# Reassignment of tile pairs to the whole, Pool-split and DVE-split routes with new make and use orders, merged scratch writes in the feed, and later issue of the top-layer weight loads

A Trainium2 kernel in raw Bass, reviewed for correctness before it was run.

## The reference

~~~python
import numpy as np
import jax
import jax.numpy as jnp
def _softmax(x, axis=-1):
    return jax.nn.softmax(x, axis=axis)
def _gelu(x):
    return jax.nn.gelu(x, approximate=True)
def _silu(x):
    return jax.nn.silu(x)
def _sigmoid(x):
    return jax.nn.sigmoid(x)
def _layernorm(x, axis=-1, eps=1e-05):
    m = jnp.mean(x, axis=axis, keepdims=True)
    v = jnp.var(x, axis=axis, keepdims=True)
    return (x - m) / jnp.sqrt(v + eps)
def _scatter_add(tgt, idx, src, axis=0):
    return tgt.at[idx].add(src)
def _segment_sum(src, seg, n):
    return jax.ops.segment_sum(src, seg, n)
kernel_name = 'mk_dlrm_tower_d1_rec_r8_cfec8c'
def setup_inputs(seed: int=0):
    np.random.seed(seed)
    _w = jnp.asarray
    def _rec_inputs():
        import jax
        import jax.numpy as jnp
        _tk = jax.random.key(seed)
        dense_ctx = jax.random.normal(jax.random.fold_in(_tk, 190), (1024, 16), jnp.float32)
        ids = jnp.stack([jax.random.randint(jax.random.fold_in(_tk, 200 + f), (1024,), 0, v, jnp.int32) for f, v in enumerate([12500, 12500, 12500, 12500, 125000, 1000, 1000, 12500, 125000, 125000, 1250, 1000, 1250, 125000, 1000, 1000, 1250, 1000, 1000, 125000, 1250, 1250, 1250, 1250, 1000, 125000, 1250, 125000, 1250, 1250, 12500, 1000])], axis=1)
        tbl_0 = 0.05 * jax.random.normal(jax.random.fold_in(_tk, 500 + 0), (12500, 16), jnp.float32)
        tbl_1 = 0.05 * jax.random.normal(jax.random.fold_in(_tk, 500 + 1), (12500, 16), jnp.float32)
        tbl_2 = 0.05 * jax.random.normal(jax.random.fold_in(_tk, 500 + 2), (12500, 16), jnp.float32)
        tbl_3 = 0.05 * jax.random.normal(jax.random.fold_in(_tk, 500 + 3), (12500, 16), jnp.float32)
        tbl_4 = 0.05 * jax.random.normal(jax.random.fold_in(_tk, 500 + 4), (125000, 16), jnp.float32)
        tbl_5 = 0.05 * jax.random.normal(jax.random.fold_in(_tk, 500 + 5), (1000, 16), jnp.float32)
        tbl_6 = 0.05 * jax.random.normal(jax.random.fold_in(_tk, 500 + 6), (1000, 16), jnp.float32)
        tbl_7 = 0.05 * jax.random.normal(jax.random.fold_in(_tk, 500 + 7), (12500, 16), jnp.float32)
        tbl_8 = 0.05 * jax.random.normal(jax.random.fold_in(_tk, 500 + 8), (125000, 16), jnp.float32)
        tbl_9 = 0.05 * jax.random.normal(jax.random.fold_in(_tk, 500 + 9), (125000, 16), jnp.float32)
        tbl_10 = 0.05 * jax.random.normal(jax.random.fold_in(_tk, 500 + 10), (1250, 16), jnp.float32)
        tbl_11 = 0.05 * jax.random.normal(jax.random.fold_in(_tk, 500 + 11), (1000, 16), jnp.float32)
        tbl_12 = 0.05 * jax.random.normal(jax.random.fold_in(_tk, 500 + 12), (1250, 16), jnp.float32)
        tbl_13 = 0.05 * jax.random.normal(jax.random.fold_in(_tk, 500 + 13), (125000, 16), jnp.float32)
        tbl_14 = 0.05 * jax.random.normal(jax.random.fold_in(_tk, 500 + 14), (1000, 16), jnp.float32)
        tbl_15 = 0.05 * jax.random.normal(jax.random.fold_in(_tk, 500 + 15), (1000, 16), jnp.float32)
        tbl_16 = 0.05 * jax.random.normal(jax.random.fold_in(_tk, 500 + 16), (1250, 16), jnp.float32)
        tbl_17 = 0.05 * jax.random.normal(jax.random.fold_in(_tk, 500 + 17), (1000, 16), jnp.float32)
        tbl_18 = 0.05 * jax.random.normal(jax.random.fold_in(_tk, 500 + 18), (1000, 16), jnp.float32)
        tbl_19 = 0.05 * jax.random.normal(jax.random.fold_in(_tk, 500 + 19), (125000, 16), jnp.float32)
        tbl_20 = 0.05 * jax.random.normal(jax.random.fold_in(_tk, 500 + 20), (1250, 16), jnp.float32)
        tbl_21 = 0.05 * jax.random.normal(jax.random.fold_in(_tk, 500 + 21), (1250, 16), jnp.float32)
        tbl_22 = 0.05 * jax.random.normal(jax.random.fold_in(_tk, 500 + 22), (1250, 16), jnp.float32)
        tbl_23 = 0.05 * jax.random.normal(jax.random.fold_in(_tk, 500 + 23), (1250, 16), jnp.float32)
        tbl_24 = 0.05 * jax.random.normal(jax.random.fold_in(_tk, 500 + 24), (1000, 16), jnp.float32)
        tbl_25 = 0.05 * jax.random.normal(jax.random.fold_in(_tk, 500 + 25), (125000, 16), jnp.float32)
        tbl_26 = 0.05 * jax.random.normal(jax.random.fold_in(_tk, 500 + 26), (1250, 16), jnp.float32)
        tbl_27 = 0.05 * jax.random.normal(jax.random.fold_in(_tk, 500 + 27), (125000, 16), jnp.float32)
        tbl_28 = 0.05 * jax.random.normal(jax.random.fold_in(_tk, 500 + 28), (1250, 16), jnp.float32)
        tbl_29 = 0.05 * jax.random.normal(jax.random.fold_in(_tk, 500 + 29), (1250, 16), jnp.float32)
        tbl_30 = 0.05 * jax.random.normal(jax.random.fold_in(_tk, 500 + 30), (12500, 16), jnp.float32)
        tbl_31 = 0.05 * jax.random.normal(jax.random.fold_in(_tk, 500 + 31), (1000, 16), jnp.float32)
        _rk = jax.random.fold_in(_tk, 7)
        W_top1 = 0.0606339 * jax.random.normal(jax.random.fold_in(_tk, 801), (272, 512), jnp.float32)
        W_top2 = 0.0441942 * jax.random.normal(jax.random.fold_in(_tk, 802), (512, 256), jnp.float32)
        W_top3 = 0.0625 * jax.random.normal(jax.random.fold_in(_tk, 803), (256, 1), jnp.float32)
        b_top1 = jnp.zeros((512,), jnp.float32)
        b_top2 = jnp.zeros((256,), jnp.float32)
        return (dense_ctx, ids, tbl_0, tbl_1, tbl_2, tbl_3, tbl_4, tbl_5, tbl_6, tbl_7, tbl_8, tbl_9, tbl_10, tbl_11, tbl_12, tbl_13, tbl_14, tbl_15, tbl_16, tbl_17, tbl_18, tbl_19, tbl_20, tbl_21, tbl_22, tbl_23, tbl_24, tbl_25, tbl_26, tbl_27, tbl_28, tbl_29, tbl_30, tbl_31, W_top1, b_top1, W_top2, b_top2, W_top3)
    dense_ctx, ids, tbl_0, tbl_1, tbl_2, tbl_3, tbl_4, tbl_5, tbl_6, tbl_7, tbl_8, tbl_9, tbl_10, tbl_11, tbl_12, tbl_13, tbl_14, tbl_15, tbl_16, tbl_17, tbl_18, tbl_19, tbl_20, tbl_21, tbl_22, tbl_23, tbl_24, tbl_25, tbl_26, tbl_27, tbl_28, tbl_29, tbl_30, tbl_31, W_top1, b_top1, W_top2, b_top2, W_top3 = _rec_inputs()
    def _L0_rec_setup():
        import jax, jax.numpy as jnp
        import numpy as np
        NUM_FIELDS = 32
        EMBED_DIM = 16
        BATCH = 512
        CROSS_SIZES = [128, 128, 128]
        def _cin_forward(x, Ws, bs):
            x0 = x
            h = x
            xs = []
            n_layers = len(Ws)
            for i in range(n_layers):
                B, F, E = x0.shape
                G = h.shape[1]
                z = (x0[:, :, None, :] * h[:, None, :, :]).reshape(B, F * G, E)
                y = jax.nn.relu(jnp.einsum('oc,bce->boe', Ws[i], z) + bs[i][None, :, None])
                if i != n_layers - 1:
                    half = y.shape[1] // 2
                    x_keep, h = (y[:, :half, :], y[:, half:, :])
                else:
                    x_keep, h = (y, y)
                xs.append(x_keep)
            return jnp.sum(jnp.concatenate(xs, axis=1), axis=2)
        key = jax.random.key(seed)
        ks = jax.random.split(key, 8)
        x = jax.random.normal(ks[0], (BATCH, NUM_FIELDS, EMBED_DIM), dtype=jnp.float32)
        prev = NUM_FIELDS
        inp = {'x': x}
        for i, cs in enumerate(CROSS_SIZES):
            in_ch = NUM_FIELDS * prev
            scale = 1.0 / np.sqrt(in_ch)
            inp[f'W{i}'] = jax.random.uniform(ks[1 + 2 * i], (cs, in_ch), dtype=jnp.float32, minval=-scale, maxval=scale)
            inp[f'b{i}'] = jax.random.uniform(ks[2 + 2 * i], (cs,), dtype=jnp.float32, minval=-scale, maxval=scale)
            prev = cs // 2
        return inp
    _L0_rec_all = _L0_rec_setup()
    _L0_rec_in = {k: v for k, v in _L0_rec_all.items() if k in ('W0', 'b0', 'W1', 'b1', 'W2', 'b2')}
    del _L0_rec_all
    return {'dense_ctx': dense_ctx, 'ids': ids, 'tbl_0': tbl_0, 'tbl_1': tbl_1, 'tbl_2': tbl_2, 'tbl_3': tbl_3, 'tbl_4': tbl_4, 'tbl_5': tbl_5, 'tbl_6': tbl_6, 'tbl_7': tbl_7, 'tbl_8': tbl_8, 'tbl_9': tbl_9, 'tbl_10': tbl_10, 'tbl_11': tbl_11, 'tbl_12': tbl_12, 'tbl_13': tbl_13, 'tbl_14': tbl_14, 'tbl_15': tbl_15, 'tbl_16': tbl_16, 'tbl_17': tbl_17, 'tbl_18': tbl_18, 'tbl_19': tbl_19, 'tbl_20': tbl_20, 'tbl_21': tbl_21, 'tbl_22': tbl_22, 'tbl_23': tbl_23, 'tbl_24': tbl_24, 'tbl_25': tbl_25, 'tbl_26': tbl_26, 'tbl_27': tbl_27, 'tbl_28': tbl_28, 'tbl_29': tbl_29, 'tbl_30': tbl_30, 'tbl_31': tbl_31, 'W_top1': W_top1, 'b_top1': b_top1, 'W_top2': W_top2, 'b_top2': b_top2, 'W_top3': W_top3, 'L0_rec_W0': _L0_rec_in['W0'], 'L0_rec_b0': _L0_rec_in['b0'], 'L0_rec_W1': _L0_rec_in['W1'], 'L0_rec_b1': _L0_rec_in['b1'], 'L0_rec_W2': _L0_rec_in['W2'], 'L0_rec_b2': _L0_rec_in['b2']}
def reference(dense_ctx, ids, tbl_0, tbl_1, tbl_2, tbl_3, tbl_4, tbl_5, tbl_6, tbl_7, tbl_8, tbl_9, tbl_10, tbl_11, tbl_12, tbl_13, tbl_14, tbl_15, tbl_16, tbl_17, tbl_18, tbl_19, tbl_20, tbl_21, tbl_22, tbl_23, tbl_24, tbl_25, tbl_26, tbl_27, tbl_28, tbl_29, tbl_30, tbl_31, W_top1, b_top1, W_top2, b_top2, W_top3, L0_rec_W0, L0_rec_b0, L0_rec_W1, L0_rec_b1, L0_rec_W2, L0_rec_b2):
    import jax
    import jax.numpy as jnp
    def _L0_rec_ref(x, W0, b0, W1, b1, W2, b2):
        import jax, jax.numpy as jnp
        import numpy as np
        NUM_FIELDS = 32
        EMBED_DIM = 16
        BATCH = 512
        CROSS_SIZES = [128, 128, 128]
        def _cin_forward(x, Ws, bs):
            x0 = x
            h = x
            xs = []
            n_layers = len(Ws)
            for i in range(n_layers):
                B, F, E = x0.shape
                G = h.shape[1]
                z = (x0[:, :, None, :] * h[:, None, :, :]).reshape(B, F * G, E)
                y = jax.nn.relu(jnp.einsum('oc,bce->boe', Ws[i], z) + bs[i][None, :, None])
                if i != n_layers - 1:
                    half = y.shape[1] // 2
                    x_keep, h = (y[:, :half, :], y[:, half:, :])
                else:
                    x_keep, h = (y, y)
                xs.append(x_keep)
            return jnp.sum(jnp.concatenate(xs, axis=1), axis=2)
        return _cin_forward(x, [W0, W1, W2], [b0, b1, b2])
    e = jnp.stack([tbl_0[ids[:, 0]], tbl_1[ids[:, 1]], tbl_2[ids[:, 2]], tbl_3[ids[:, 3]], tbl_4[ids[:, 4]], tbl_5[ids[:, 5]], tbl_6[ids[:, 6]], tbl_7[ids[:, 7]], tbl_8[ids[:, 8]], tbl_9[ids[:, 9]], tbl_10[ids[:, 10]], tbl_11[ids[:, 11]], tbl_12[ids[:, 12]], tbl_13[ids[:, 13]], tbl_14[ids[:, 14]], tbl_15[ids[:, 15]], tbl_16[ids[:, 16]], tbl_17[ids[:, 17]], tbl_18[ids[:, 18]], tbl_19[ids[:, 19]], tbl_20[ids[:, 20]], tbl_21[ids[:, 21]], tbl_22[ids[:, 22]], tbl_23[ids[:, 23]], tbl_24[ids[:, 24]], tbl_25[ids[:, 25]], tbl_26[ids[:, 26]], tbl_27[ids[:, 27]], tbl_28[ids[:, 28]], tbl_29[ids[:, 29]], tbl_30[ids[:, 30]], tbl_31[ids[:, 31]]], axis=1)
    z = _L0_rec_ref(e, L0_rec_W0, L0_rec_b0, L0_rec_W1, L0_rec_b1, L0_rec_W2, L0_rec_b2)
    z = z.reshape(z.shape[0], -1)
    h = jnp.concatenate([z, dense_ctx], axis=1)
    h = jnp.maximum(h @ W_top1 + b_top1, 0.0)
    h = jnp.maximum(h @ W_top2 + b_top2, 0.0)
    y = h @ W_top3
    return y
_drawn_inputs = setup_inputs
def setup_inputs(seed=0):
    import zlib
    import numpy as np
    out = dict(_drawn_inputs(seed))
    spreads = {'b_top1': (0.0, 0.35), 'b_top2': (0.0, 0.397)}
    factors = {'tbl_0': 8.0,
     'tbl_1': 8.0,
     'tbl_2': 8.0,
     'tbl_3': 8.0,
     'tbl_4': 8.0,
     'tbl_5': 8.0,
     'tbl_6': 8.0,
     'tbl_7': 8.0,
     'tbl_8': 8.0,
     'tbl_9': 8.0,
     'tbl_10': 8.0,
     'tbl_11': 8.0,
     'tbl_12': 8.0,
     'tbl_13': 8.0,
     'tbl_14': 8.0,
     'tbl_15': 8.0,
     'tbl_16': 8.0,
     'tbl_17': 8.0,
     'tbl_18': 8.0,
     'tbl_19': 8.0,
     'tbl_20': 8.0,
     'tbl_21': 8.0,
     'tbl_22': 8.0,
     'tbl_23': 8.0,
     'tbl_24': 8.0,
     'tbl_25': 8.0,
     'tbl_26': 8.0,
     'tbl_27': 8.0,
     'tbl_28': 8.0,
     'tbl_29': 8.0,
     'tbl_30': 8.0,
     'tbl_31': 8.0,
     'L0_rec_W0': 8.0,
     'L0_rec_W1': 8.0,
     'L0_rec_W2': 8.0,
     'L0_rec_b0': 4.772,
     'L0_rec_b1': 6.923,
     'L0_rec_b2': 7.269}
    for name, (base, spread) in spreads.items():
        noise = np.random.default_rng([zlib.crc32(name.encode()), seed]).standard_normal(out[name].shape)
        drawn = base * np.exp(spread * noise) if base else spread * noise
        out[name] = jnp.asarray(drawn.astype(out[name].dtype))
    for name, factor in factors.items():
        out[name] = (out[name] * factor).astype(out[name].dtype)
    return out
~~~

## The kernel before

This version passed the check below.

~~~python
import concourse.bass as bass
from concourse import mybir
from contextlib import ExitStack
FIELDS = 32
EMBED = 16
BATCH = 1024
MAPS = 128
HALF = MAPS // 2
GROUPS = 4
SAMPLES = 32
CHUNKS = BATCH // SAMPLES
COLS = SAMPLES * EMBED
PER_GROUP = SAMPLES // GROUPS
TILES = FIELDS * HALF // 128
BLOCK = 4
BLOCKS = TILES // BLOCK
PAIR = 2
PAIRS = TILES // PAIR
SHIFTS = [[0, 8, 12, 16], [8, 16, 20, 24], [4, 20, 24, 28], [12, 28, 0, 4]]
MID = BLOCK
MIDQ = FIELDS
MIDN = FIELDS // 2
ROWS = 2 * FIELDS
DENSE = 16
HID1, HID2 = 512, 256
TOP_LOADS = 7
KIND = ["P", "W", "D", "W", "P", "W", "D", "P"]
ORDER = {k: [g for g in range(PAIRS) if KIND[g] == k] for k in "WPD"}
MAKE = [0, 1, 2, 3, 4, ("low", 2), 5, 6, 7, ("low", 6)]
USE = [1, 3, 0, 2, 5, 4, 6, 7]
SPLIT = [g for g in range(PAIRS) if KIND[g] != "W"]
L0_PAIRS = 2
NW, NP, ND = (len(ORDER[k]) for k in "WPD")
WRING, PRING, DRING = 4, 3, 2
W_CHUNK = 2 * NW + L0_PAIRS
assert W_CHUNK % WRING == 0 and 2 * NP % PRING == 0 and 2 * ND % DRING == 0
def shift(k, quarter):
    return SHIFTS[quarter][k // BLOCK] + k % BLOCK
def is_last(c):
    return isinstance(c, int) and c == CHUNKS - 1
def whole0(c, g):
    return g if isinstance(c, int) and c == 0 else L0_PAIRS + W_CHUNK * (c - 1) + NW + g
def number(layer, c, g):
    kind, j = KIND[g], ORDER[KIND[g]].index(g)
    if kind == "W":
        before = 0 if layer == 1 else NW + (0 if is_last(c) else L0_PAIRS)
        return L0_PAIRS + W_CHUNK * c + before + j
    n = NP if kind == "P" else ND
    return 2 * n * c + (layer - 1) * n + j
def slot0(c, g):
    return (g if isinstance(c, int) and c == 0 else L0_PAIRS + NW + g) % WRING
def slot(layer, c, g):
    kind = KIND[g]
    at_zero = number(layer, CHUNKS - 1 if is_last(c) else 0, g)
    return at_zero % {"W": WRING, "P": PRING, "D": DRING}[kind]
def wait(eng, semaphore, count):
    if not (isinstance(count, int) and count < 1):
        eng.wait_ge(semaphore, count)
def dlrm_tower(nc, tables, ids, field_base, dense_t, w0a, w0b, w0ma, w0mb,
               w1_whole, w1_split, w2_whole, w2_split,
               bias0, bias1, bias2, wt1, bt1, wt2, bt2, wt3, out):
    fp32 = mybir.dt.float32
    fp32r = mybir.dt.float32r
    i32 = mybir.dt.int32
    ALU = mybir.AluOpType
    ACT = mybir.ActivationFunctionType
    AX = mybir.AxisListType
    ctx = ExitStack()
    with ctx:
        def sb(name, shape, dt=fp32):
            return ctx.enter_context(nc.sbuf_tensor(name, shape, dt))
        def sem(name):
            return ctx.enter_context(nc.semaphore(name))
        scratch = nc.dram_tensor("x_scratch", [CHUNKS, ROWS, COLS], fp32, kind="Internal")
        ids_sb = sb("ids_sb", [128, CHUNKS * PER_GROUP], i32)
        base_sb = sb("base_sb", [128, 1])
        rows_sb = sb("rows_sb", [128, CHUNKS * PER_GROUP], i32)
        rows_now = [sb(f"rows_now{s}", [128, PER_GROUP], i32) for s in range(2)]
        gathered = [sb(f"gathered{s}", [128, PER_GROUP * EMBED]) for s in range(2)]
        xsh = [sb(f"xsh{s}", [128, TILES, COLS]) for s in range(2)]
        xall = [sb(f"xall{s}", [128, COLS]) for s in range(2)]
        whole = [sb(f"whole{s}", [128, PAIR, COLS]) for s in range(WRING)]
        pfull = sb("pfull", [128, PRING, PAIR, COLS])
        phigh = [sb(f"phigh{s}", [128, PAIR, COLS], fp32r) for s in range(PRING)]
        plow = [sb(f"plow{s}", [128, PAIR, COLS], fp32r) for s in range(PRING)]
        dhigh = [sb(f"dhigh{s}", [128, PAIR, COLS], fp32r) for s in range(DRING)]
        dlow = [sb(f"dlow{s}", [128, PAIR, COLS], fp32r) for s in range(DRING)]
        zmid = sb("zmid", [128, COLS])
        kept01 = [sb(f"kept01{s}", [128, COLS]) for s in range(2)]
        kept2 = [sb(f"kept2{s}", [128, COLS]) for s in range(2)]
        pool01 = sb("pool01", [128, BATCH])
        pool2 = sb("pool2", [128, BATCH])
        w0ma_sb = sb("w0ma_sb", [128, MAPS])
        w0mb_sb = sb("w0mb_sb", [128, MAPS])
        w0 = sb("w0", [128, BLOCK, MAPS])
        w0m = sb("w0m", [128, MAPS])
        ww = {n: sb(f"w{n}_whole", [128, PAIR * NW, MAPS]) for n in (1, 2)}
        wh = {n: sb(f"w{n}_high", [128, PAIR * len(SPLIT), MAPS], fp32r) for n in (1, 2)}
        wl = {n: sb(f"w{n}_low", [128, PAIR * len(SPLIT), MAPS], fp32r) for n in (1, 2)}
        bias = [sb(f"bias{n}_sb", [128, 1]) for n in range(3)]
        wt1_sb = sb("wt1_sb", [128, 2, HID1])
        wt1d_sb = sb("wt1d_sb", [DENSE, HID1])
        dense_sb = sb("dense_sb", [DENSE, BATCH])
        bt1_sb = sb("bt1_sb", [128, HID1 // 128])
        wt2_sb = sb("wt2_sb", [128, HID1 // 128, HID2])
        bt2_sb = sb("bt2_sb", [128, HID2 // 128])
        wt3_sb = sb("wt3_sb", [128, HID2 // 128])
        hid1 = xsh[0][:, 0:HID1 // 128 * 2, :].rearrange("p (m h) n -> p m (h n)", h=2)
        hid2 = xsh[1][:, 0:HID2 // 128 * 2, :].rearrange("p (m h) n -> p m (h n)", h=2)
        flat = pfull[:, :, :, :].rearrange("p s t n -> p (s t n)")
        n_split = PAIR * len(SPLIT) * MAPS
        wraw = {n: flat[:, (n - 1) * n_split:n * n_split].rearrange("p (t m) -> p t m", m=MAPS)
                for n in (1, 2)}
        w0a_sb = whole[2][:, 0, :].rearrange("p (t m) -> p t m", m=MAPS)
        w0b_sb = whole[2][:, 1, :].rearrange("p (t m) -> p t m", m=MAPS)
        y_sb = whole[3][0:1, :, :].rearrange("p t n -> p (t n)")
        banks = ctx.enter_context(nc.psum_tensor("banks", [128, 8, COLS], fp32))
        y0, y1, y2 = (banks[:, n, :] for n in range(3))
        h1, h2 = (banks[:, n, :] for n in range(3, 5))
        xps = banks[:, 5, :]
        dfull = banks[:, 6:8, :]
        ids_loaded = sem("ids_loaded")
        rows_ready = sem("rows_ready")
        rows_staged = sem("rows_staged")
        gather_done = [sem(f"gather_done{s}") for s in range(2)]
        scratch_written = [sem(f"scratch_written{s}") for s in range(2)]
        xall_loaded = [sem(f"xall_loaded{s}") for s in range(2)]
        xsh_loaded = [[sem(f"xsh_loaded{s}_{b}") for b in range(BLOCKS)] for s in range(2)]
        w0_loaded = sem("w0_loaded")
        w12_loaded = sem("w12_loaded")
        bias_loaded = sem("bias_loaded")
        top_loaded = sem("top_loaded")
        w0_ready = sem("w0_ready")
        weights_staged = sem("weights_staged")
        high_weights = sem("high_weights")
        low_weights = sem("low_weights")
        xps_ready = sem("xps_ready")
        made = {k: sem(f"made_{k}") for k in "WPD"}
        high = {k: sem(f"high_{k}") for k in "PD"}
        low = {k: sem(f"low_{k}") for k in "PD"}
        used = {k: sem(f"used_{k}") for k in "WPD"}
        mid_ready = sem("mid_ready")
        y0_ready = sem("y0_ready")
        h1_ready = sem("h1_ready")
        h2_ready = sem("h2_ready")
        kept0_ready = sem("kept0_ready")
        kept1_ready = sem("kept1_ready")
        kept2_ready = sem("kept2_ready")
        pooled01 = sem("pooled01")
        pooled2 = sem("pooled2")
        hid1_psum = sem("hid1_psum")
        hid1_ready = sem("hid1_ready")
        hid2_psum = sem("hid2_psum")
        hid2_ready = sem("hid2_ready")
        y_psum = sem("y_psum")
        y_ready = sem("y_ready")
        y_stored = sem("y_stored")
        def shifted_rows(first, tiles):
            return bass.AP(tensor=scratch, offset=first * COLS,
                           ap=[[ROWS * COLS, CHUNKS], [COLS, FIELDS], [COLS, tiles], [1, COLS]])
        block = ctx.enter_context(nc.Block())
        def out_ready(eng, layer, c):
            g = USE[-1]
            eng.wait_ge(used[KIND[g]], number(layer, c, g) + 1)
        @block.sync
        def _(sp):
            sp.dma_start(ids_sb[:, :], ids).then_inc(ids_loaded, 16)
            sp.dma_start(base_sb[:, :], field_base).then_inc(ids_loaded, 16)
            def feed(c, s, i, first=False):
                sp.wait_ge(gather_done[s], 16 * PER_GROUP * (i + 1))
                for copy in range(2):
                    for j in range(GROUPS):
                        sp.dma_start(
                            scratch[c, copy * FIELDS:(copy + 1) * FIELDS,
                                    j * PER_GROUP * EMBED:(j + 1) * PER_GROUP * EMBED],
                            gathered[s][j * FIELDS:(j + 1) * FIELDS, :],
                        ).then_inc(scratch_written[s], 16)
                sp.wait_ge(scratch_written[s], 16 * 2 * GROUPS * (i + 1))
                for b in range(BLOCKS):
                    if not first:
                        g = b * BLOCK // PAIR + 1
                        sp.wait_ge(made[KIND[g]], number(2, c - 2, g) + 1)
                    for q in range(GROUPS):
                        sp.dma_start(
                            xsh[s][q * FIELDS:(q + 1) * FIELDS, b * BLOCK:(b + 1) * BLOCK, :],
                            shifted_rows(SHIFTS[q][b], BLOCK)[c],
                        ).then_inc(xsh_loaded[s][b], 16)
                    if b == 0:
                        for j in range(GROUPS):
                            sp.dma_start(xall[s][j * FIELDS:(j + 1) * FIELDS, :],
                                         scratch[c, 0:FIELDS, :]).then_inc(xall_loaded[s], 16)
            for s in range(2):
                feed(s, s, 0, first=True)
            with sp.Fori(1, CHUNKS // 2) as i:
                for s in range(2):
                    feed(2 * i + s, s, i)
            sp.wait_ge(y_ready, 2)
            sp.dma_start(out.rearrange("b one -> one b"), y_sb).then_inc(y_stored, 16)
            sp.wait_ge(y_stored, 16)
        @block.gpsimd
        def _(pool):
            def stage_rows(c, s):
                nc.gpsimd.tensor_copy(rows_now[s][:, :], rows_sb[:, bass.ds(c * PER_GROUP, PER_GROUP)]
                                      ).then_inc(rows_staged, 1)
                pool.wait_ge(rows_staged, 1)
                pool.sem_inc(rows_staged, -1)
            def gather(s, n):
                pool.indirect_dma_start(
                    out=gathered[s][:, n * EMBED:(n + 1) * EMBED], out_offset=None,
                    in_=tables,
                    in_offset=bass.IndirectOffsetOnAxis(ap=rows_now[s][:, n:n + 1], axis=0),
                ).then_inc(gather_done[s], 16)
            def take_low(layer, c, g):
                n, k = number(layer, c, g), slot(layer, c, g)
                pool.wait_ge(high["P"], n + 1)
                wait(pool, used["P"], n - PRING + 1)
                nc.gpsimd.tensor_tensor(plow[k][:, :, :], pfull[:, k, :, :], phigh[k][:, :, :],
                                        ALU.subtract).then_inc(low["P"], 1)
            half = PER_GROUP // 2
            share = [half * (j + 1) // NP - half * j // NP for j in range(NP)]
            def free_buffer(s, i):
                pool.wait_ge(scratch_written[s], 16 * 2 * GROUPS * (i + 1))
            def chunk(c, s, i):
                for layer, ahead, first in ((1, 2, half), (2, 3, 0)):
                    gathers = not (isinstance(c, int) and c + ahead >= CHUNKS)
                    to = s if ahead == 2 else 1 - s
                    if gathers and first == 0:
                        free_buffer(to, i + s)
                        stage_rows(c + ahead, to)
                    n = first
                    for j, g in enumerate(ORDER["P"]):
                        take_low(layer, c, g)
                        for _ in range(share[j] if gathers else 0):
                            gather(to, n)
                            n += 1
            pool.wait_ge(rows_ready, 1)
            for s in range(2):
                stage_rows(s, s)
                for n in range(PER_GROUP):
                    gather(s, n)
            free_buffer(0, 0)
            stage_rows(2, 0)
            for n in range(half):
                gather(0, n)
            for s in range(2):
                chunk(s, s, 0)
            with pool.Fori(1, CHUNKS // 2 - 2) as i:
                for s in range(2):
                    chunk(2 * i + s, s, i)
            for c in range(CHUNKS - 4, CHUNKS):
                chunk(c, c % 2, c // 2)
        @block.scalar
        def _(act):
            act.dma_start(w0a_sb, w0a).then_inc(w0_loaded, 16)
            act.dma_start(w0b_sb, w0b).then_inc(w0_loaded, 16)
            act.dma_start(w0ma_sb[MIDQ:MIDQ + MIDN, :], w0ma).then_inc(w0_loaded, 16)
            act.dma_start(w0mb_sb[MIDQ:MIDQ + MIDN, :], w0mb).then_inc(w0_loaded, 16)
            for n, b in enumerate((bias0, bias1, bias2)):
                act.dma_start(bias[n][:, :], b).then_inc(bias_loaded, 16)
            for n, w in ((1, w1_split), (2, w2_split)):
                act.dma_start(wraw[n], w).then_inc(weights_staged, 16)
            for n, w in ((1, w1_whole), (2, w2_whole)):
                act.dma_start(ww[n][:, :, :], w).then_inc(w12_loaded, 16)
            act.wait_ge(weights_staged, 2 * 16)
            for n in (1, 2):
                nc.scalar.copy(wh[n][:, :, :], wraw[n]).then_inc(high_weights, 1)
            top = [(wt1_sb[:, :, :], wt1[0:2 * 128, :].rearrange("(t p) n -> p t n", p=128)),
                   (wt1d_sb[:, :], wt1[2 * 128:2 * 128 + DENSE, :]),
                   (dense_sb[:, :], dense_t), (bt1_sb[:, :], bt1),
                   (wt2_sb[:, :, :], wt2.rearrange("(t p) n -> p t n", p=128)),
                   (bt2_sb[:, :], bt2), (wt3_sb[:, :], wt3)]
            act.wait_ge(bias_loaded, 3 * 16)
            def relu(dst, src, b):
                return nc.scalar.activation(dst, src, ACT.Relu, bias=b)
            def copy_x(c, s, i):
                act.wait_ge(xall_loaded[s], 16 * GROUPS * (i + 1))
                wait(act, mid_ready, c)
                nc.scalar.copy(xps, xall[s][:, :]).then_inc(xps_ready, 1)
            def take_high(layer, c, g):
                kind, n, k = KIND[g], number(layer, c, g), slot(layer, c, g)
                full = pfull[:, k, :, :] if kind == "P" else dfull
                act.wait_ge(made[kind], n + 1)
                wait(act, used[kind], n - (PRING if kind == "P" else DRING) + 1)
                nc.scalar.copy((phigh if kind == "P" else dhigh)[k][:, :, :], full
                               ).then_inc(high[kind], 1)
            def after_layer0(c, s):
                act.wait_ge(y0_ready, c + 1)
                if not (isinstance(c, int) and c == 0):
                    g = PAIRS - 1
                    act.wait_ge(made[KIND[g]], number(1, c - 1, g) + 1)
                relu(h1[0:HALF, :], y0[HALF:MAPS, :], bias[0][HALF:MAPS, :])
                relu(h1[HALF:MAPS, :], y0[HALF:MAPS, :], bias[0][HALF:MAPS, :]).then_inc(h1_ready, 1)
                wait(act, pooled01, c - 1)
                relu(kept01[s][0:HALF, :], y0[0:HALF, :], bias[0][0:HALF, :]).then_inc(kept0_ready, 1)
            def after_layer2(c, s):
                out_ready(act, 2, c)
                wait(act, pooled2, c - 1)
                relu(kept2[s][:, :], y2, bias[2][:, :]).then_inc(kept2_ready, 1)
            def chunk(c, s, i, first=False, last=False):
                for g in SPLIT[:2]:
                    take_high(1, c, g)
                if not first:
                    after_layer2(c - 1, 1 - s)
                if not last:
                    copy_x(c + 1, 1 - s, i + s)
                for g in SPLIT[2:]:
                    take_high(1, c, g)
                out_ready(act, 1, c)
                relu(h2[0:HALF, :], y1[0:HALF, :], bias[1][0:HALF, :])
                relu(h2[HALF:MAPS, :], y1[0:HALF, :], bias[1][0:HALF, :]).then_inc(h2_ready, 1)
                take_high(2, c, SPLIT[0])
                relu(kept01[s][HALF:MAPS, :], y1[HALF:MAPS, :], bias[1][HALF:MAPS, :]
                     ).then_inc(kept1_ready, 1)
                take_high(2, c, SPLIT[1])
                if not last:
                    after_layer0(c + 1, 1 - s)
                for g in SPLIT[2:]:
                    take_high(2, c, g)
            copy_x(0, 0, 0)
            for dst, src in top:
                act.dma_start(dst, src).then_inc(top_loaded, 16)
            after_layer0(0, 0)
            for s in range(2):
                chunk(s, s, 0, first=s == 0)
            with act.Fori(1, CHUNKS // 2 - 1) as i:
                for s in range(2):
                    chunk(2 * i + s, s, i)
            for s in range(2):
                chunk(CHUNKS - 2 + s, s, CHUNKS // 2 - 1, last=s == 1)
            after_layer2(CHUNKS - 1, 1)
            act.wait_ge(top_loaded, TOP_LOADS * 16)
            for n in range(2):
                for m in range(HID1 // 128):
                    act.wait_ge(hid1_psum, n * (HID1 // 128) + m + 1)
                    relu(hid1[:, m, n * COLS:(n + 1) * COLS], banks[:, n * 4 + m, :],
                         bt1_sb[:, m:m + 1]).then_inc(hid1_ready, 1)
            for n in range(2):
                for m in range(HID2 // 128):
                    act.wait_ge(hid2_psum, n * (HID2 // 128) + m + 1)
                    relu(hid2[:, m, n * COLS:(n + 1) * COLS], banks[:, n * 2 + m, :],
                         bt2_sb[:, m:m + 1]).then_inc(hid2_ready, 1)
            for n in range(2):
                act.wait_ge(y_psum, n + 1)
                nc.scalar.copy(y_sb[:, n * COLS:(n + 1) * COLS], banks[0:1, 4 + n, :]).then_inc(y_ready, 1)
        @block.vector
        def _(dve):
            dve.wait_ge(ids_loaded, 2 * 16)
            nc.vector.tensor_scalar(rows_sb[:, :], ids_sb[:, :], base_sb[:, 0:1], None,
                                    ALU.add).then_inc(rows_ready, 1)
            dve.wait_ge(w0_loaded, 4 * 16)
            nc.vector.tensor_copy(w0[0:FIELDS, 0, :], w0a_sb[0:FIELDS, 0, :]).then_inc(w0_ready, 1)
            for q in range(1, GROUPS):
                part = slice(q * FIELDS, (q + 1) * FIELDS)
                nc.vector.tensor_tensor(w0[part, 0, :], w0a_sb[part, 0, :], w0b_sb[part, 0, :],
                                        ALU.add).then_inc(w0_ready, 1)
            nc.vector.tensor_tensor(w0[:, 1:BLOCK, :], w0a_sb[:, 1:BLOCK, :], w0b_sb[:, 1:BLOCK, :],
                                    ALU.add).then_inc(w0_ready, 1)
            mid = slice(MIDQ, MIDQ + MIDN)
            nc.vector.tensor_tensor(w0m[mid, :], w0ma_sb[mid, :], w0mb_sb[mid, :],
                                    ALU.add).then_inc(w0_ready, 1)
            for n in (1, 2):
                dve.wait_ge(high_weights, n)
                nc.vector.tensor_tensor(wl[n][:, :, :], wraw[n], wh[n][:, :, :],
                                        ALU.subtract).then_inc(low_weights, 1)
            def twice(t):
                return t.unsqueeze(1).to_broadcast([128, PAIR, COLS])
            def make(layer, c, s, g):
                kind, n, k = KIND[g], number(layer, c, g), slot(layer, c, g)
                if kind == "W":
                    wait(dve, used["W"], n - WRING + 1)
                    dst = whole[k][:, :, :]
                elif kind == "P":
                    wait(dve, low["P"], n - PRING + 1)
                    dst = pfull[:, k, :, :]
                else:
                    wait(dve, low["D"], n)
                    dst = dfull
                nc.vector.tensor_tensor(dst, xsh[s][:, g * PAIR:(g + 1) * PAIR, :],
                                        twice(h1 if layer == 1 else h2), ALU.mult
                                        ).then_inc(made[kind], 1)
            def take_low(layer, c, g):
                n, k = number(layer, c, g), slot(layer, c, g)
                dve.wait_ge(high["D"], n + 1)
                wait(dve, used["D"], n - DRING + 1)
                nc.vector.tensor_tensor(dlow[k][:, :, :], dfull, dhigh[k][:, :, :],
                                        ALU.subtract).then_inc(low["D"], 1)
            def layer0(c, s, i):
                dve.wait_ge(xps_ready, c + 1)
                dve.wait_ge(xsh_loaded[s][0], 16 * GROUPS * (i + 1))
                for g in range(L0_PAIRS):
                    n = whole0(c, g)
                    wait(dve, used["W"], n - WRING + 1)
                    nc.vector.tensor_tensor(whole[slot0(c, g)][:, :, :],
                                            xsh[s][:, g * PAIR:(g + 1) * PAIR, :], twice(xps),
                                            ALU.mult).then_inc(made["W"], 1)
                dve.wait_ge(xsh_loaded[s][MID // BLOCK], 16 * GROUPS * (i + 1))
                wait(dve, y0_ready, c)
                nc.vector.tensor_tensor(zmid[mid, :], xsh[s][mid, MID, :], xps[mid, :],
                                        ALU.mult).then_inc(mid_ready, 1)
            def pool_kept2(c, s):
                dve.wait_ge(kept2_ready, c + 1)
                nc.vector.tensor_reduce(pool2[:, bass.ds(c * SAMPLES, SAMPLES)],
                                        kept2[s][:, :].rearrange("p (b e) -> p b e", e=EMBED),
                                        axis=AX.X, op=ALU.add).then_inc(pooled2, 1)
            def pool_kept01(c, s):
                dve.wait_ge(kept0_ready, c + 1)
                dve.wait_ge(kept1_ready, c + 1)
                nc.vector.tensor_reduce(pool01[:, bass.ds(c * SAMPLES, SAMPLES)],
                                        kept01[s][:, :].rearrange("p (b e) -> p b e", e=EMBED),
                                        axis=AX.X, op=ALU.add).then_inc(pooled01, 1)
            def chunk(c, s, i, first=False, last=False):
                for layer, h_ready in ((1, h1_ready), (2, h2_ready)):
                    dve.wait_ge(h_ready, c + 1)
                    for step in MAKE:
                        if isinstance(step, tuple):
                            take_low(layer, c, step[1])
                            if layer == 1 and step == MAKE[5] and not first:
                                pool_kept2(c - 1, 1 - s)
                            continue
                        if layer == 1 and step % (BLOCK // PAIR) == 0:
                            dve.wait_ge(xsh_loaded[s][step * PAIR // BLOCK], 16 * GROUPS * (i + 1))
                        make(layer, c, s, step)
                    if layer == 1 and not last:
                        layer0(c + 1, 1 - s, i + s)
                pool_kept01(c, s)
            layer0(0, 0, 0)
            for s in range(2):
                chunk(s, s, 0, first=s == 0)
            with dve.Fori(1, CHUNKS // 2 - 1) as i:
                for s in range(2):
                    chunk(2 * i + s, s, i)
            for s in range(2):
                chunk(CHUNKS - 2 + s, s, CHUNKS // 2 - 1, last=s == 1)
            pool_kept2(CHUNKS - 1, 1)
        @block.tensor
        def _(pe):
            def contract(layer, c, y):
                for g in USE:
                    kind, n, k = KIND[g], number(layer, c, g), slot(layer, c, g)
                    start, stop = g == USE[0], g == USE[-1]
                    if kind == "W":
                        pe.wait_ge(made["W"], n + 1)
                        j = ORDER["W"].index(g) * PAIR
                        terms = [(ww[layer][:, j + t, :], whole[k][:, t, :]) for t in range(PAIR)]
                    else:
                        pe.wait_ge(low[kind], n + 1)
                        j = SPLIT.index(g) * PAIR
                        zh, zl = (phigh, plow) if kind == "P" else (dhigh, dlow)
                        terms = []
                        for t in range(PAIR):
                            terms += [(wh[layer][:, j + t, :], zh[k][:, t, :]),
                                      (wh[layer][:, j + t, :], zl[k][:, t, :]),
                                      (wl[layer][:, j + t, :], zh[k][:, t, :])]
                    for m, (w, z) in enumerate(terms):
                        last = nc.tensor.matmul(y, w, z, start=start and m == 0,
                                                stop=stop and m == len(terms) - 1)
                    last.then_inc(used[kind], 1)
            def layer0(c):
                wait(pe, kept0_ready, c)
                for g in range(L0_PAIRS):
                    pe.wait_ge(made["W"], whole0(c, g) + 1)
                    for t in range(PAIR):
                        last = nc.tensor.matmul(y0, w0[:, g * PAIR + t, :], whole[slot0(c, g)][:, t, :],
                                                start=g == 0 and t == 0, stop=False)
                    last.then_inc(used["W"], 1)
                pe.wait_ge(mid_ready, c + 1)
                nc.tensor.matmul(y0, w0m[MIDQ:MIDQ + MIDN, :], zmid[MIDQ:MIDQ + MIDN, :],
                                 start=False, stop=True).then_inc(y0_ready, 1)
            def chunk(c, last=False):
                wait(pe, kept1_ready, c)
                contract(1, c, y1)
                if not last:
                    layer0(c + 1)
                wait(pe, kept2_ready, c)
                contract(2, c, y2)
            pe.wait_ge(w0_ready, GROUPS + 2)
            layer0(0)
            pe.wait_ge(w12_loaded, 2 * 16)
            pe.wait_ge(low_weights, 2)
            for c in range(2):
                chunk(c)
            with pe.Fori(1, CHUNKS // 2 - 1) as i:
                for s in range(2):
                    chunk(2 * i + s)
            for s in range(2):
                chunk(CHUNKS - 2 + s, last=s == 1)
            pe.wait_ge(top_loaded, TOP_LOADS * 16)
            pe.wait_ge(pooled01, CHUNKS)
            pe.wait_ge(pooled2, CHUNKS)
            for n in range(2):
                cols = slice(n * COLS, (n + 1) * COLS)
                for m in range(HID1 // 128):
                    maps = slice(m * 128, (m + 1) * 128)
                    bank = banks[:, n * 4 + m, :]
                    nc.tensor.matmul(bank, wt1_sb[:, 0, maps], pool01[:, cols], start=True, stop=False)
                    nc.tensor.matmul(bank, wt1_sb[:, 1, maps], pool2[:, cols], start=False, stop=False)
                    nc.tensor.matmul(bank, wt1d_sb[:, maps], dense_sb[:, cols],
                                     start=False, stop=True).then_inc(hid1_psum, 1)
            for n in range(2):
                cols = slice(n * COLS, (n + 1) * COLS)
                pe.wait_ge(hid1_ready, (n + 1) * (HID1 // 128))
                for m in range(HID2 // 128):
                    for k in range(HID1 // 128):
                        last = nc.tensor.matmul(banks[:, n * 2 + m, :],
                                                wt2_sb[:, k, m * 128:(m + 1) * 128], hid1[:, k, cols],
                                                start=k == 0, stop=k == HID1 // 128 - 1)
                    last.then_inc(hid2_psum, 1)
            for n in range(2):
                cols = slice(n * COLS, (n + 1) * COLS)
                pe.wait_ge(hid2_ready, (n + 1) * (HID2 // 128))
                for k in range(HID2 // 128):
                    last = nc.tensor.matmul(banks[0:1, 4 + n, :], wt3_sb[:, k:k + 1], hid2[:, k, cols],
                                            start=k == 0, stop=k == HID2 // 128 - 1)
                last.then_inc(y_psum, 1)
def kernel(**inputs):
    import numpy as np
    import concourse.bacc as bacc
    from concourse.bass_utils import run_bass_kernel_spmd
    a = {k: np.asarray(v) for k, v in inputs.items()}
    tables = [a[f"tbl_{f}"] for f in range(FIELDS)]
    first_row = np.cumsum([0] + [t.shape[0] for t in tables[:-1]])
    ids = a["ids"].reshape(CHUNKS, GROUPS, PER_GROUP, FIELDS).transpose(1, 3, 0, 2)
    p = np.arange(128)[:, None]
    shifts = np.array([[shift(k, q) for k in range(TILES)] for q in range(GROUPS)])[p[:, 0] // FIELDS]
    field = (p % FIELDS + shifts) % FIELDS
    w0 = a["L0_rec_W0"].reshape(MAPS, FIELDS, FIELDS)
    own, other = np.broadcast_to(p % FIELDS, (128, BLOCK)), field[:, :BLOCK]
    mid = np.arange(MIDN)
    w1 = a["L0_rec_W1"].reshape(MAPS, FIELDS, HALF)
    w2 = a["L0_rec_W2"].reshape(MAPS, FIELDS, HALF)
    swap = np.r_[HALF:MAPS, 0:HALF]
    w1 = w1[swap][:, field, p % HALF].transpose(1, 2, 0)
    w2 = w2[:, field, p % HALF].transpose(1, 2, 0)
    whole_tiles = [g * PAIR + t for g in ORDER["W"] for t in range(PAIR)]
    split_tiles = [g * PAIR + t for g in SPLIT for t in range(PAIR)]
    arrays = {
        "tables": np.concatenate(tables, axis=0),
        "ids": ids.reshape(128, CHUNKS * PER_GROUP),
        "field_base": np.tile(first_row, GROUPS).astype(np.float32)[:, None],
        "dense_t": a["dense_ctx"].T,
        "w0a": w0[:, own, other].transpose(1, 2, 0),
        "w0b": w0[:, other, own].transpose(1, 2, 0),
        "w0ma": w0[:, mid, mid + MIDN].T,
        "w0mb": w0[:, mid + MIDN, mid].T,
        "w1_whole": w1[:, whole_tiles],
        "w1_split": w1[:, split_tiles],
        "w2_whole": w2[:, whole_tiles],
        "w2_split": w2[:, split_tiles],
        "bias0": a["L0_rec_b0"][:, None],
        "bias1": a["L0_rec_b1"][swap][:, None],
        "bias2": a["L0_rec_b2"][:, None],
        "wt1": a["W_top1"],
        "bt1": a["b_top1"].reshape(HID1 // 128, 128).T,
        "wt2": a["W_top2"],
        "bt2": a["b_top2"].reshape(HID2 // 128, 128).T,
        "wt3": a["W_top3"].reshape(HID2 // 128, 128).T,
    }
    nc = bacc.Bacc("TRN2", target_bir_lowering=False, num_devices=1)
    arrays = {f"in_{k}": np.ascontiguousarray(v) for k, v in arrays.items()}
    args = [nc.dram_tensor(k, v.shape, mybir.dt.from_np(v.dtype), kind="ExternalInput").ap()
            for k, v in arrays.items()]
    args.append(nc.dram_tensor("out_y", (BATCH, 1), mybir.dt.float32, kind="ExternalOutput").ap())
    dlrm_tower(nc, *args)
    return run_bass_kernel_spmd(nc, [arrays], core_ids=[0]).results[0]["out_y"]
~~~

## The change

The change spreads the eight tile pairs differently over the three routes. The two PSUM-staged "D" pairs move to 4 and 7, the "P" pairs become 0, 2 and 5, and the make and use orders follow. Each chunk's gathered rows go to the doubled scratch image with four broadcast-source DMAs instead of eight plain ones, which halves SP's issue work there. The top-layer weight loads move behind the first two chunks, so that they do not compete with the start-up traffic.

~~~diff
--- before.py
+++ after.py
@@ -23,12 +23,12 @@
 ROWS = 2 * FIELDS
 DENSE = 16
 HID1, HID2 = 512, 256
 TOP_LOADS = 7
-KIND = ["P", "W", "D", "W", "P", "W", "D", "P"]
+KIND = ["P", "W", "P", "W", "D", "P", "W", "D"]
 ORDER = {k: [g for g in range(PAIRS) if KIND[g] == k] for k in "WPD"}
-MAKE = [0, 1, 2, 3, 4, ("low", 2), 5, 6, 7, ("low", 6)]
-USE = [1, 3, 0, 2, 5, 4, 6, 7]
+MAKE = [0, 1, 2, 3, 4, 5, ("low", 4), 6, 7, ("low", 7)]
+USE = [1, 3, 0, 2, 4, 6, 5, 7]
 SPLIT = [g for g in range(PAIRS) if KIND[g] != "W"]
 L0_PAIRS = 2
 NW, NP, ND = (len(ORDER[k]) for k in "WPD")
 WRING, PRING, DRING = 4, 3, 2
@@ -158,8 +158,12 @@
         def shifted_rows(first, tiles):
             return bass.AP(tensor=scratch, offset=first * COLS,
                            ap=[[ROWS * COLS, CHUNKS], [COLS, FIELDS], [COLS, tiles], [1, COLS]])
         block = ctx.enter_context(nc.Block())
+        def both_copies(j):
+            return bass.AP(tensor=scratch, offset=j * PER_GROUP * EMBED,
+                           ap=[[ROWS * COLS, CHUNKS], [COLS, FIELDS], [FIELDS * COLS, 2],
+                               [1, PER_GROUP * EMBED]])
         def out_ready(eng, layer, c):
             g = USE[-1]
             eng.wait_ge(used[KIND[g]], number(layer, c, g) + 1)
         @block.sync
@@ -167,16 +171,15 @@
             sp.dma_start(ids_sb[:, :], ids).then_inc(ids_loaded, 16)
             sp.dma_start(base_sb[:, :], field_base).then_inc(ids_loaded, 16)
             def feed(c, s, i, first=False):
                 sp.wait_ge(gather_done[s], 16 * PER_GROUP * (i + 1))
-                for copy in range(2):
-                    for j in range(GROUPS):
-                        sp.dma_start(
-                            scratch[c, copy * FIELDS:(copy + 1) * FIELDS,
-                                    j * PER_GROUP * EMBED:(j + 1) * PER_GROUP * EMBED],
-                            gathered[s][j * FIELDS:(j + 1) * FIELDS, :],
-                        ).then_inc(scratch_written[s], 16)
-                sp.wait_ge(scratch_written[s], 16 * 2 * GROUPS * (i + 1))
+                for j in range(GROUPS):
+                    sp.dma_start(
+                        both_copies(j)[c],
+                        gathered[s][j * FIELDS:(j + 1) * FIELDS, :].unsqueeze(1)
+                        .to_broadcast([FIELDS, 2, PER_GROUP * EMBED]),
+                    ).then_inc(scratch_written[s], 16)
+                sp.wait_ge(scratch_written[s], 16 * GROUPS * (i + 1))
                 for b in range(BLOCKS):
                     if not first:
                         g = b * BLOCK // PAIR + 1
                         sp.wait_ge(made[KIND[g]], number(2, c - 2, g) + 1)
@@ -218,9 +221,9 @@
                                         ALU.subtract).then_inc(low["P"], 1)
             half = PER_GROUP // 2
             share = [half * (j + 1) // NP - half * j // NP for j in range(NP)]
             def free_buffer(s, i):
-                pool.wait_ge(scratch_written[s], 16 * 2 * GROUPS * (i + 1))
+                pool.wait_ge(scratch_written[s], 16 * GROUPS * (i + 1))
             def chunk(c, s, i):
                 for layer, ahead, first in ((1, 2, half), (2, 3, 0)):
                     gathers = not (isinstance(c, int) and c + ahead >= CHUNKS)
                     to = s if ahead == 2 else 1 - s
@@ -316,13 +319,13 @@
                     after_layer0(c + 1, 1 - s)
                 for g in SPLIT[2:]:
                     take_high(2, c, g)
             copy_x(0, 0, 0)
+            after_layer0(0, 0)
+            for s in range(2):
+                chunk(s, s, 0, first=s == 0)
             for dst, src in top:
                 act.dma_start(dst, src).then_inc(top_loaded, 16)
-            after_layer0(0, 0)
-            for s in range(2):
-                chunk(s, s, 0, first=s == 0)
             with act.Fori(1, CHUNKS // 2 - 1) as i:
                 for s in range(2):
                     chunk(2 * i + s, s, i)
             for s in range(2):
@@ -413,9 +416,9 @@
                     dve.wait_ge(h_ready, c + 1)
                     for step in MAKE:
                         if isinstance(step, tuple):
                             take_low(layer, c, step[1])
-                            if layer == 1 and step == MAKE[5] and not first:
+                            if layer == 1 and step == MAKE[6] and not first:
                                 pool_kept2(c - 1, 1 - s)
                             continue
                         if layer == 1 and step % (BLOCK // PAIR) == 0:
                             dve.wait_ge(xsh_loaded[s][step * PAIR // BLOCK], 16 * GROUPS * (i + 1))
~~~

## The check

The check is the build for the chip, then a run in the instruction-level simulator with its race detector on. The run must end, and the outputs must be finite and agree with the reference within bounds. The ways it can end:

A. it passes
B. a data race: two accesses to the same memory (SBUF, PSUM or DRAM) that nothing orders, a PSUM bank conflict among them
C. a semaphore race: a wait that different increments can meet, or an increment or clear that is not ordered with a wait and can change what the wait sees
D. deadlock or hang: instructions wait on each other for ever, whether the build finds the cycle, the simulator stops, or the run times out
E. NaN or inf turns up in an output or on the way
F. wrong values: finite, but they differ from the reference by more than the check allows
G. a read of memory that was never written or still holds another tile's data, or an access out of bounds
H. the build refuses the kernel: no space, an operand or instruction that the hardware rules do not allow, or a check of the builder such as low-precision accumulation
I. the chip stops the program with an error

## The review, before the run

**Route numbering.** `KIND` gives P = 0, 2, 5, W = 1, 3, 6 and D = 4, 7, so NP, NW and ND stay 3, 3 and 2 and the ring assertions still hold. `number()` requires each kind to be made, split and used in `ORDER` order.
- `MAKE` visits the pairs as 0..7.
- `USE` visits W as 1, 3, 6, P as 0, 2, 5 and D as 4, 7.
- `SPLIT` is 0, 2, 4, 5, 7.

All three agree. The host packs weights from the same `ORDER["W"]` and `SPLIT`, so the `j` offsets match.

**dfull (banks 6 and 7), one buffer.** DVE writes pair 4, makes pair 5, then runs `("low", 4)` before making 7. `make` waits `low["D"]` >= n, which the preceding low step meets. ACT reads only after `made["D"]`, and DVE's low waits `high["D"]`. Meanwhile DVE reads h1 or h2 in bank 3 or 4, so no bank is shared.

**Deadlock is the least trusted place.** ACT's `SPLIT[:2]` is now two P pairs, so the copy of pair 4 sits behind `after_layer2(c-1)` and `copy_x(c+1)`, and DVE's low 4 waits for it.
- `after_layer2(c-1)` needs `used["D"]` for pair 7 of the previous layer 2, and `pooled2` >= c-2. Both come from finished DVE chunks.
- `copy_x(c+1)` needs `mid_ready` >= c+1, set by `layer0(c)` in the previous DVE chunk. It also needs xall from feed(c+1), whose block 0 waits for `made` of pair 1 in layer 2 of chunk c-1.
- In layer 2, pair 4 sits behind `after_layer0(c+1)`. That needs PE's `layer0(c+1)`, whose DVE products are made before layer 2 begins.

No edge points back to DVE's later work.

**W ring.** In layer 1 the third W is n = 8c+4 and needs `used` >= 8c+1, which is pair 3 of the previous layer 2. PE uses that pair second. In layer 2 it is n = 8c+9 and needs >= 8c+6, the first layer-0 pair of c+1. PE can reach both.

**P and D rings.** Layer 1's pair 7 copy needs `used["D"]` >= 4c, the previous chunk's last use. Pair 5 needs `used["P"]` >= 6c. Both are reached. The last chunk gives D a total of 4·32 = 128, equal to what `out_ready(2, 31)` asks.

**xsh reuse.** Feed waits on g = 1, 3, 5, 7, now kinds W, W, P, D. Each is the later pair of its block in `MAKE`, so one completion covers both reads on the in-order DVE.

**h1 and h2 reuse.** h1 is rewritten after `made` of pair 7, still the last make. h2 is rewritten after `used` of pair 7, which follows DVE's low 7 and hence the previous layer 2.

**Scratch writes.** `both_copies(j)[c]` is [32, 2, 128] with steps 512, 16384 and 1 from column 128j. It covers rows f and f+32, as the two former DMAs did. The source has the same shape with step 0 in the middle. The Trainium skill's "DMA: Bandwidth & Descriptors" allows a repeated source and asks only that each destination element be named once, which holds. Partitions stay in dim 0, and the runs are 512 bytes.

**Counts.** Four DMAs give 64 per feed. The wait in `feed` and the one in `free_buffer` both became `16 * GROUPS * (i + 1)`, and nothing else waits on `scratch_written`. A buffer's next gathers follow that wait, so later increments cannot meet an earlier wait.

**pool_kept2.** `MAKE[6]` is `("low", 4)`, so the call still runs once per chunk. ACT wrote kept2 before pair 4's high copy.

**Top loads.** Seven DMAs against `TOP_LOADS` = 7, into buffers with no alias. PE and ACT wait before first use.

**Aliases.** wraw takes 2560 of pfull's 3072 columns, and DVE reads it before its first make. `whole[2]` is first overwritten by n = 2, after the w0 sums. Banks 6 and 7 are reused only after `pooled01` reaches 32, behind the final low 7.

**Numerics.** Three whole and five split pairs, as before.

**Build.** No allocation grows. `unsqueeze(1).to_broadcast` and an indexed `bass.AP` already appear in the passing version, though the broadcast is new as a DMA source.

A 0.91, B 0.02, C 0.01, D 0.03, E 0.005, F 0.01, G 0.005, H 0.01, I 0.00
Forecast: A.

## The result

The version passed the check.

## Which parts matter

Each of these was run through the same check:

- the change without its part at lines 171 to 178 (from `for copy in range(2):`) of the kernel before: failed with a semaphore race ("SemaphoreRace: Pool (I-410) waits for semaphore $105 scratch_written0 >= 64, which can be met by SP (I-55) (incremented it to 16), SP (I-56) (incremented it to 32), SP (I-57) (incremented it to 48), SP (I-58) (incremented it to 64) and also by SP (I-59) (incremented it to 80), SP (I-60) (incremented it to 96), SP (I-61) (incremented it to 112), SP (I-62) (incremented it to 128): on hardware the wait may pass after either.")
- the change without its part at lines 222 to 222 (from `pool.wait_ge(scratch_written[s], 16 * 2 * GROUPS * (i + 1))`) of the kernel before: deadlocked ("DeadlockException: Deadlock detected! / simulate(): machine quiescent with 43 timeline(s) still parked — deadlock: /   core 0 I-1203: parked on SemWait { wait: SyncWait { sync_type: semaphore, id: 139, ant_name: Some("h2_ready"), wait_mode: sem_ge_imm, wait_value: Some(1), wait_reg: None }, receive_overhead_ns: 11 }")
- the change without its part at lines 320 to 321 (from `for dst, src in top:`) of the kernel before: failed with a data race ("RaceCondition: Single-core race (core 0) / WRITE(wt1_sb) without proper synchronization with prior op WRITE(wt1_sb) that updates top_loaded to 16, but this WRITE only waited on top_loaded >= 0. Both are SDMA packets (numbered per (queue, engine) ring, over the whole run, in the order their producers registered them): prior is packets on HWDGE queue of Activation (qActDynamicHW) engines 0,1,2,3,4,5,6,7,8,9,10,11,12,13,14,15 (#11 on engine 0); current is packets on HWDGE queue of Activation (qActDynamicHW) engines 0,1,2,3,4,5,6,7,8,9,10,11,12,13,14,15 (#18")

## Why

**Scratch writes and their counts.** `feed` now issues four scratch DMAs per chunk, each adding 16, so `scratch_written[s]` rises by 64 per feed. Two waits follow it: `sp.wait_ge(scratch_written[s], 16 * GROUPS * (i + 1))` in `feed` and `pool.wait_ge(scratch_written[s], 16 * GROUPS * (i + 1))` in `free_buffer`. Two runs show that writer and waiter had to change together.

With the eight-DMA feed kept and the new `free_buffer`, the check reported a semaphore race. Pool's wait for 64 could be met by the fourth DMA while four more were due, up to 128. Those later DMAs still read `gathered[s]`, which Pool's next gathers overwrite.

With the new feed and the old `free_buffer`, the program deadlocked. On Pool, `free_buffer(0, 0)` stands before `stage_rows(2, 0)` and the gathers for chunk 2. It then asks for 128, and the first feed on buffer 0 gives 64. The next increments come from SP's feed of chunk 2. There `sp.wait_ge(gather_done[s], 16 * PER_GROUP * (i + 1))` stands before the DMAs and asks for 256, which needs the gathers behind Pool's wait. So Pool waits for SP and SP for Pool.

The printed `h2_ready` >= 1 is further down the chain. Pool never reaches `take_low`, PE parks on `low["P"]`, ACT parks in `out_ready(act, 1, c)`, and DVE parks at the start of layer 2.

With both edits, the count waited for is the last one before the buffer's next gathers, and those follow the wait.

**Broadcast source.** `both_copies(j)[c]` has shape [32, 2, 128] and names each scratch element once: rows f and f+32, columns from 128j. The zero step is only on the source. A middle step other than `FIELDS * COLS` would have put the second copy on wrong rows (not run).

**Top loads.** The run that kept the early loop raced on `wt1_sb`. The later loop was still present, so the seven loads were issued twice. ACT issues 4 + 3 + 2 + 2 = 11 DMAs before them, which fits the printed #11 and, seven later, #18. The full change has one loop, and `TOP_LOADS` is still 7. The run shows that the old loop must go when the new one comes. It does not show that early loading is wrong, since the kernel before loaded early and passed.

**Routes.** Every kind counts its products by position in `ORDER`, so MAKE, SPLIT and USE must each visit a kind in that order. They do: P 0, 2, 5; W 1, 3, 6; D 4, 7. `dfull` has one slot, guarded by `wait(dve, low["D"], n)`. `("low", 4)` stands before 7 in MAKE. Placed after 7, DVE would wait in `make` for its own later step (not run).

**ACT's new order.** In layer 1 the first D pair's high copy, now pair 4's, follows `after_layer2(c - 1, 1 - s)` and `copy_x(c + 1, 1 - s, i + s)`. From DVE, both need work that it finished before it reaches `("low", 4)`; what they need from PE, Pool and SP rests on such work and on earlier ACT steps.

**The MAKE index.** `MAKE[6]` is `("low", 4)`. Had `MAKE[5]` stayed, it would name the integer 5. The comparison stands inside the tuple branch, so `pool_kept2` would never run inside `chunk`. ACT would then park at `wait(act, pooled2, c - 1)` when `after_layer2` reaches chunk 2 (not run).

**What is not settled.** No run left out a part of the route change, so its safety rests on the whole version passing and on reading. The numeric margin and any gain in speed are not shown.

## On a chip

The runs above are in the simulator, so the zero-step DMA source and the start-up timing remain to be seen on a chip. The Trainium skill's "DMA: Bandwidth & Descriptors" says a DMA source may repeat and that only the full semaphore count means the data has landed, which the waits for 64 per feed respect. For the new ACT and DVE order, the safety on a chip rests on the code's semaphores and on each engine's program order, and no chip run is shown.

## The review in hindsight

The forecast was right. The deciding step was the count: "Four DMAs give 64 per feed", followed by the check that both waits changed and that "A buffer's next gathers follow that wait, so later increments cannot meet an earlier wait". The two runs with one half left out failed at exactly that pairing, once as a semaphore race and once as a deadlock.

"Seven DMAs against `TOP_LOADS` = 7" likewise covers the count that the third run broke by issuing the loads twice.

The place named least trustworthy, ACT's order around pair 4, held in the passing run but was not tested by any run with a part left out. Its closing sentence, "No edge points back to DVE's later work", is a fair summary of the edges listed before it. The note on `MAKE[6]` says why the new index works, though not what the old one would have done.

## What to carry to other kernels

When several DMAs on one semaphore are merged, recount the increments per trip and find every wait on that semaphore in every engine's program. A wait left too low can pass in the middle of the group, and one left too high can wait for increments that lie behind itself. When a block of loads is moved, confirm that the old copy is gone, because a second issue writes the same buffers, and here nothing ordered the two.
